# A change to a kernel

A Trainium2 kernel in Tile for eight cores. Each change is traced through the code before it is run; then its result is given, and at the end why.

## The inputs

From the reference program:

~~~python
kernel_name = 'mk_macaron_d1_jaxref_r8_023bc1'
_drawn_inputs = setup_float32
def setup_float32(seed: int=0):
    np.random.seed(seed)
    _w = jnp.asarray
    def _L0_attn_setup():
        import jax, jax.numpy as jnp
        import numpy as np
        KEY_DIM = 16
        key = jax.random.key(0)
        k1, k2, k3, k4, k5 = jax.random.split(key, 5)
        B, N, D, H, KD, VD = (2, 256, 128, 16, 16, 64)
        return {'x': jax.random.normal(k1, (B, N, D), dtype=jnp.float32), 'query_proj': jax.random.normal(k2, (H, KD, D), dtype=jnp.float32) * 0.02, 'key_proj': jax.random.normal(k3, (H, KD, D), dtype=jnp.float32) * 0.02, 'value_proj': jax.random.normal(k4, (H, VD, D), dtype=jnp.float32) * 0.02, 'output_proj': jax.random.normal(k5, (D, H, VD), dtype=jnp.float32) * 0.02}
    _L0_attn_in = _L0_attn_setup()
    def _L0_ffn_setup():
        import jax, jax.numpy as jnp
        import numpy as np
        NS, L, H = (8, 256, 128)
        M, E, K = (512, 8, 2)
        EPS = 1e-09
        key = jax.random.key(0)
        ks = jax.random.split(key, 5)
        s = 0.02
        return {'x': jax.random.normal(ks[0], (NS, L, H), jnp.float32), 'Wr': jax.random.normal(ks[1], (H, E), jnp.float32) * s, 'br': jnp.zeros((E,), jnp.float32), 'W1': jax.random.normal(ks[2], (E, H, M), jnp.float32) * s, 'b1': jnp.zeros((E, M), jnp.float32), 'W2': jax.random.normal(ks[3], (E, M, H), jnp.float32) * s, 'b2': jnp.zeros((E, H), jnp.float32)}
    _L0_ffn_in = _L0_ffn_setup()
    _d = {'L0_attn_x': _L0_attn_in['x'], 'L0_attn_query_proj': _L0_attn_in['query_proj'], 'L0_attn_key_proj': _L0_attn_in['key_proj'], 'L0_attn_value_proj': _L0_attn_in['value_proj'], 'L0_attn_output_proj': _L0_attn_in['output_proj'], 'L0_ffn_Wr': _L0_ffn_in['Wr'], 'L0_ffn_br': _L0_ffn_in['br'], 'L0_ffn_W1': _L0_ffn_in['W1'], 'L0_ffn_b1': _L0_ffn_in['b1'], 'L0_ffn_W2': _L0_ffn_in['W2'], 'L0_ffn_b2': _L0_ffn_in['b2']}
    _x0 = _d['L0_attn_x']
    _d['L0_attn_x'] = jax.random.normal(jax.random.fold_in(jax.random.key(0), 1), (2, 1024, 128), dtype=_x0.dtype)
    del _x0
    return _d
def setup_float32(seed=0):
    import zlib
    import numpy as np
    out = dict(_drawn_inputs(seed))
    spreads = {'L0_ffn_br': (0.0, 0.1), 'L0_ffn_b1': (0.0, 0.469), 'L0_ffn_b2': (0.0, 0.1)}
    factors = {'L0_attn_query_proj': 8.0,
     'L0_attn_key_proj': 8.0,
     'L0_attn_value_proj': 8.0,
     'L0_attn_output_proj': 8.0}
    for name, (base, spread) in spreads.items():
        noise = np.random.default_rng([zlib.crc32(name.encode()), seed]).standard_normal(out[name].shape)
        drawn = base * np.exp(spread * noise) if base else spread * noise
        out[name] = jnp.asarray(drawn.astype(out[name].dtype))
    for name, factor in factors.items():
        out[name] = (out[name] * factor).astype(out[name].dtype)
    return out
def setup_inputs():
    return {k: jnp.asarray(v).astype(jnp.bfloat16) for k, v in setup_float32(0).items()}
~~~

## The kernel

This version passes the check below.

~~~python
from concourse import mybir
import concourse.bass as bass
BF = mybir.dt.bfloat16
F32 = mybir.dt.float32
U32 = mybir.dt.uint32
I32 = mybir.dt.int32
AF = mybir.ActivationFunctionType
OP = mybir.AluOpType
AX = mybir.AxisListType
G = [list(range(8))]
E, H, M = 8, 128, 512
LN_EPS = 1e-5
EPS = 1e-9
Z_LO, Z_HI = 1e-25, 1e32
def input_shard_spec():
    return {"L0_attn_x": ("core_a", ("core_b", "hbm"), None)}
def kernel(tc, ins, outs):
    nc = tc.nc
    V, A, P, T, S = nc.vector, nc.scalar, nc.gpsimd, nc.tensor, nc.sync
    out = outs[0]
    pools = []
    def pool(c):
        pools.append(c)
        return c.__enter__()
    const = pool(tc.sbuf_pool(name="const", bufs=1))
    wk = pool(tc.sbuf_pool(name="wk", bufs=2))
    ep = pool(tc.sbuf_pool(name="ep", bufs=6))
    bigp = pool(tc.psum_pool(name="bigp", bufs=3))
    smp = pool(tc.psum_pool(name="smp", bufs=2))
    def ct(shape, dt, name):
        return const.tile(shape, dt, name=name)
    def big():
        return bigp.tile([128, 1024], F32, name="big")
    def sm(dt=F32):
        return smp.tile([128, 512 if dt == F32 else 1024], dt, name="sm")
    x_sb = ct([128, 2, 128], BF, "x_sb")
    wr_sb = ct([128, E], BF, "wr_sb")
    wr_l = ct([128, E], BF, "wr_l")
    br_b = ct([128, E], BF, "br_b")
    b2_sb = ct([128, H], BF, "b2_sb")
    w1_sb = ct([128, E, M], BF, "w1_sb")
    w1p = ct([128, E, M], BF, "w1p")
    w2_sb = ct([128, E, 4, H], BF, "w2_sb")
    qp_sb = ct([128, 2, 128], BF, "qp_sb")
    kp_sb = ct([128, 2, 128], BF, "kp_sb")
    vp_sb = ct([128, 8, 128], BF, "vp_sb")
    op_sb = ct([128, 1024], BF, "op_sb")
    ident = ct([128, 128], BF, "ident")
    pm = ct([128, 128], BF, "pm")
    mhalf = ct([128, 2], F32, "mhalf")
    iota8 = ct([128, E], F32, "iota8")
    xn1 = ct([128, 2, 128], BF, "xn1")
    xn2 = ct([128, 2, 128], BF, "xn2")
    wepad = ct([128, 2, 128], BF, "wepad")
    wq = ct([128, 2, 128], BF, "wq")
    wkk = ct([128, 4, 128], BF, "wkk")
    wvo = ct([128, 16, 128], BF, "wvo")
    sel = ct([128, 2, 512], BF, "sel")
    wrh = ct([128, E], BF, "wrh")
    wrd = ct([128, E], F32, "wrd")
    wrl = ct([128, E], BF, "wrl")
    wz = ct([128, 512], BF, "wz")
    w1b = ct([128, 3, M], BF, "w1b")
    dum = ct([128, 2], F32, "dum")
    ones = ct([128, 1], BF, "ones")
    ET = mybir.EngineType
    order = tc.manual_schedule(engines={ET.PE, ET.Activation, ET.DVE, ET.Pool, ET.SP})
    order.__enter__()
    V.memset(dum[:], 0.0)
    V.memset(wz[:], 0.0)
    P.memset(ones[:], 1.0)
    V.memset(xn1[:, :, 127:128], 1.0)
    V.memset(b2_sb[:], 0.0)
    V.memset(wepad[:], 0.0)
    P.memset(ident[:], 0.0)
    P.affine_select(ident[:], ident[:], pattern=[[-1, 128]], compare_op=OP.not_equal, fill=1.0, base=0, channel_multiplier=1)
    P.affine_select(pm[:], ident[:], pattern=[[0, 128]], compare_op=OP.not_equal, fill=-1.0, base=-127, channel_multiplier=1)
    P.memset(mhalf[:], -0.5)
    P.iota(iota8[:], pattern=[[1, E]], base=0, channel_multiplier=0, allow_small_or_imprecise_dtypes=True)
    W1 = ins["L0_ffn_W1"].rearrange("e h m -> h e m")
    W2 = ins["L0_ffn_W2"].rearrange("e (p c) h -> p e (c h)", c=4)
    def ld1(lo, hi):
        S.dma_start(out=w1_sb[:, lo:hi, :], in_=W1[:, lo:hi, :])
    def ld2(lo, hi):
        S.dma_start(out=w2_sb[:, lo:hi], in_=W2[:, lo:hi].rearrange("p e (c h) -> p e c h", c=4))
    A.dma_start(out=wr_sb[:], in_=ins["L0_ffn_Wr"][:, :])
    A.dma_start(out=wr_l[:], in_=ins["L0_ffn_Wr"][127:128, :].to_broadcast([128, E]))
    A.dma_start(out=br_b[:], in_=ins["L0_ffn_br"][:].unsqueeze(0).to_broadcast([128, E]))
    A.activation(dum[:, 0:1], dum[:, 0:1], AF.Gelu)
    S.dma_start(out=x_sb[:], in_=ins["L0_attn_x"][0].rearrange("(t p) d -> p t d", p=128))
    ld1(0, 2)
    S.dma_start(out=w1p[127:128, :, :], in_=ins["L0_ffn_b1"][:, :].unsqueeze(0))
    ld1(2, 4)
    S.dma_start(out=w1b[0:127], in_=W1[127:128, 2:5, :].to_broadcast([127, 3, M]))
    ld2(0, 2)
    ld1(4, 6)
    ld2(2, 4)
    ld1(6, 8)
    ld2(4, 6)
    ld2(6, 8)
    S.dma_start(out=b2_sb[0:E, :], in_=ins["L0_ffn_b2"][:, :])
    S.dma_start(out=qp_sb[:], in_=ins["L0_attn_query_proj"].rearrange("a b d -> (a b) d").rearrange("(t p) d -> p t d", p=128))
    S.dma_start(out=kp_sb[:], in_=ins["L0_attn_key_proj"].rearrange("a b d -> (a b) d").rearrange("(t p) d -> p t d", p=128))
    S.dma_start(out=op_sb[:], in_=ins["L0_attn_output_proj"].rearrange("d h v -> d (h v)"))
    S.dma_start(out=vp_sb[:], in_=ins["L0_attn_value_proj"].rearrange("h v d -> (h v) d").rearrange("(t p) d -> p t d", p=128))
    def warm(n, cols=512):
        wt = big()
        for _ in range(n):
            T.matmul(wt[:, 0:cols], wz[:, 0:128], wz[:, 0:cols], start=True, stop=True)
    def filled(n):
        ps = sm()
        for _ in range(n):
            T.matmul(ps[:], wz[:, 0:128], wz[:], start=True, stop=True)
        return ps
    def ln_stats(xs, st, mv):
        for t in range(2):
            V.bn_stats(st[:, t, :], xs[t])
        for t in range(2):
            V.bn_aggr(mv[:, t, :], st[:, t, :])
    def ln_tiles():
        return wk.tile([128, 2, 6], F32, name="st"), wk.tile([128, 2, 2], F32, name="mv")
    def ln_norm(xs, mv, xn, width, xT, meanwhile=None):
        ve = wk.tile([128, 2], F32, name="ve")
        rs = wk.tile([128, 2], F32, name="rs")
        V.tensor_scalar(ve[:], mv[:, :, 1], LN_EPS, None, OP.add)
        P.tensor_tensor(rs[:], ve[:], mhalf[:], OP.pow)
        tp = meanwhile() if meanwhile is not None else None
        if tp is None:
            tp = bigp.tile([128, 2048], BF, name="big")
        for t in range(2):
            V.tensor_scalar(xn[:, t, 0:width], xs[t][:, 0:width], mv[:, t, 0:1], rs[:, t:t + 1], OP.subtract, OP.mult)
            T.transpose(tp[:, t * 128:(t + 1) * 128], xn[:, t, :], ident[:])
        V.tensor_copy(xT[:], tp[:, 0:256])
    def router(xT, we, first):
        lg = sm()
        for t in range(2):
            T.matmul(lg[:, t * E:(t + 1) * E], xT[:, t * 128:(t + 1) * 128], wrh[:], start=True, stop=False)
            T.matmul(lg[:, t * E:(t + 1) * E], xT[:, t * 128:(t + 1) * 128], wrl[:], start=False, stop=True)
        lgs = wk.tile([128, 2, E], F32, name="lgs")
        srt = wk.tile([128, 2, E], F32, name="srt")
        idx = wk.tile([128, 2, E], U32, name="idx")
        dif = wk.tile([128, 2], F32, name="dif")
        th = wk.tile([128, 2], F32, name="th")
        idf = wk.tile([128, 2, 2], F32, name="idf")
        oh = wk.tile([128, 2, 2, E], F32, name="oh")
        f = wk.tile([128, 2, 2], F32, name="f")
        V.tensor_tensor(lgs[:], lg[:, 0:2 * E].rearrange("p (t e) -> p t e", t=2), br_b[:].unsqueeze(1).to_broadcast([128, 2, E]), OP.add)
        for t in range(2):
            V.max(srt[:, t, :], lgs[:, t, :])
        V.tensor_tensor(dif[:], srt[:, :, 0], srt[:, :, 1], OP.subtract)
        first()
        A.activation(th[:], dif[:], AF.Tanh, scale=0.5)
        for t in range(2):
            V.max_index(idx[:, t, :], srt[:, t, :], lgs[:, t, :])
        V.tensor_copy(idf[:], idx[:, :, 0:2])
        V.tensor_tensor(oh[:], iota8[:].unsqueeze(1).unsqueeze(1).to_broadcast([128, 2, 2, E]), idf[:].unsqueeze(3).to_broadcast([128, 2, 2, E]), OP.is_equal)
        c = 0.5 * 0.5 / (1.0 + EPS + EPS * EPS)
        V.tensor_scalar(f[:, :, 0], th[:], c, c, OP.mult, OP.add)
        V.tensor_scalar(f[:, :, 1], th[:], -c, c, OP.mult, OP.add)
        V.tensor_tensor(oh[:], oh[:], f[:].unsqueeze(3).to_broadcast([128, 2, 2, E]), OP.mult)
        V.tensor_tensor(we[:], oh[:, :, 0, :], oh[:, :, 1, :], OP.add)
    def ffn(xT, x, acc, prep, dst, bs):
        we = wk.tile([128, 2, E], F32, name="we")
        hts = {}
        def up(e):
            hp = big()
            for c in range(4):
                T.matmul(hp[:, c * 256:(c + 1) * 256], w1p[:, e, c::4], xT[:], start=True, stop=True)
            hts[e] = hp
        def act(e):
            hT = wk.tile([128, 4, 256], BF, name="hT", bufs=3)
            if e < E - 1:
                A.activation(hT[:].rearrange("p c f -> p (c f)"), hts[e][:], AF.Gelu)
            else:
                for t in range(2):
                    A.activation(hT[:, :, t * 128:(t + 1) * 128], hts[e][:].rearrange("p (c f) -> p c f", c=4)[:, :, t * 128:(t + 1) * 128], AF.Gelu)
            hts[e] = hT
        b2 = {}
        late_a = late_b = None
        def bias2(e):
            if e == bs[0]:
                V.tensor_copy(wepad[:, :, 0:E], we[:])
            elif e == bs[1]:
                tp = bigp.tile([128, 2048], BF, name="big")
                for t in range(2):
                    T.transpose(tp[:, t * 128:(t + 1) * 128], wepad[:, t, :], ident[:])
                b2["weT"] = weT = wk.tile([128, 256], BF, name="weT")
                V.tensor_copy(weT[:], tp[:, 0:256])
            elif e == bs[2]:
                yb = (late_a if e == E - 3 else big())[:, 512:768]
                for t in range(2):
                    T.matmul(yb[:, t * 128:(t + 1) * 128], b2["weT"][:, t * 128:(t + 1) * 128], b2_sb[:], start=True, stop=True)
                V.tensor_tensor(acc[:].rearrange("p t d -> p (t d)"), acc[:].rearrange("p t d -> p (t d)"), yb, OP.add)
        up(0)
        def first():
            act(0)
            up(1)
        router(xT, we, first)
        act(1)
        for e in range(E):
            if e + 2 < E:
                up(e + 2)
                act(e + 2)
            prep(e)
            if e == E - 3:
                late_a = big()
            bias2(e)
            hT = hts[e]
            yp = sm()
            if e < E - 3:
                yp = [yp[:, 0:128], yp[:, 128:256]]
            elif e == E - 3:
                yp = [yp[:, 0:128], late_a[:, 0:128]]
            elif e == E - 2:
                late_b = big()
                yp = [yp[:, 0:128], late_b[:, 0:128]]
            else:
                yp = [yp[:, 0:128], big()[:, 0:128]]
            for t in range(2):
                for c in range(4):
                    T.matmul(yp[t], hT[:, c, t * 128:(t + 1) * 128], w2_sb[:, e, c, :], start=(c == 0), stop=(c == 3))
            for t in range(2):
                V.scalar_tensor_tensor((dst if e == E - 1 else acc)[:, t, :], yp[t], we[:, t, e:e + 1], (acc if e else x)[:, t, :], OP.mult, OP.add)
    def prep1(e, eng):
        wp = sm()
        T.matmul(wp[:], pm[:], w1_sb[:, e, :], start=True, stop=True)
        (eng.copy if eng is A else eng.tensor_copy)(w1p[0:127, e, :], wp[0:127, :])
    warm(8)
    acc1 = ct([128, 2, 128], F32, "acc1")
    x1 = ct([128, 2, 128], F32, "x1")
    xT1 = ct([128, 256], BF, "xT1")
    st, mv = ln_tiles()
    xs1 = [x_sb[:, 0, :], x_sb[:, 1, :]]
    ln_stats(xs1, st, mv)
    prep1(0, A)
    def wr_prep():
        P.tensor_tensor(wrd[:], wr_sb[:], wr_l[:], OP.subtract)
        P.tensor_copy(wrh[:], wrd[:])
        P.tensor_tensor(wrl[:], wrd[:], wrh[:], OP.subtract)
    ln_norm(xs1, mv, xn1, 127, xT1, wr_prep)
    prep1(1, A)
    for e in range(2, 5):
        P.tensor_tensor(w1p[0:127, e, :], w1_sb[0:127, e, :], w1b[0:127, e - 2, :], OP.subtract)
    P.memset(wkk[:], 0.0)
    P.memset(sel[:], 0.0)
    for t in range(2):
        P.tensor_copy(sel[:, t, t * 128:(t + 1) * 128], ident[:])
    woT = ct([128, 8, 128], BF, "woT")
    def attn_w(src, dst, q):
        tp = bigp.tile([128, 2048], BF, name="big")
        for t in range(2):
            T.transpose(tp[:, t * 128:(t + 1) * 128], src[:, t, :], ident[:])
        if q:
            dv = dst[:].rearrange("p a (b k) -> p (a b) k", k=16)
            sv = tp[:, 0:256].rearrange("p (k b) -> p b k", k=16)
            return lambda: V.tensor_copy(dv, sv)
        dv = dst[:].rearrange("p (a v) (s u k) -> p a v s u k", v=2, u=2, k=16)
        sv = tp[:, 0:256].rearrange("p (a s v k) -> p a v s k", a=2, v=2, k=16)
        def copy():
            for v in range(2):
                V.tensor_copy(dv[:, :, v, :, v, :], sv[:, :, v])
        return copy
    def prep(e):
        if e in (0, 2):
            es_ = (5,) if e == 0 else (6, 7)
            wp = big()
            for i, k in enumerate(es_):
                T.matmul(wp[:, i * M:(i + 1) * M], pm[:], w1_sb[:, k, :], start=True, stop=True)
            V.tensor_copy(w1p[0:127, es_[0]:es_[-1] + 1, :].rearrange("p e m -> p (e m)"), wp[0:127, 0:len(es_) * M])
    ffn(xT1, x_sb, acc1, prep, x1, (1, 3, 4))
    A.activation(dum[:, 1:2], dum[:, 0:1], AF.Exp)
    tp = bigp.tile([128, 2048], BF, name="big")
    for j in range(8):
        T.transpose(tp[:, j * 128:(j + 1) * 128], op_sb[:, j * 128:(j + 1) * 128], ident[:])
    A.copy(woT[:], tp[:, 0:1024].rearrange("p (i d) -> p i d", i=8))
    late = [attn_w(kp_sb, wkk, False), attn_w(qp_sb, wq, True)]
    pid = [nc.tensor.partition_id()]
    filled(1)
    xT2 = ct([128, 256], BF, "xT2")
    xs2 = [x1[:, 0, :], x1[:, 1, :]]
    st, mv = ln_tiles()
    ln_stats(xs2, st, mv)
    rest = []
    def mid():
        for c in late:
            c()
        w = [sm(), sm(), None]
        tp = bigp.tile([128, 2048], BF, name="big")
        w[2] = big()
        for i in range(8):
            for half in range(2):
                dst = w[half][:, i * 128:(i + 1) * 128] if i < 4 else w[2][:, half * 512 + i * 128 - 512:half * 512 + i * 128 - 384]
                T.matmul(dst, vp_sb[half * 64:half * 64 + 64, i, :], woT[half * 64:half * 64 + 64, i, :], start=True, stop=True)
        def piece(half, Gi):
            src = w[2][:, half * 512:half * 512 + 512] if Gi else w[half][:]
            A.copy(wvo[:, Gi * 8 + half * 4:Gi * 8 + half * 4 + 4, :].rearrange("p s d -> p (s d)"), src)
        piece(0, 0)
        piece(1, 0)
        piece(0, 1)
        rest.append(lambda: piece(1, 1))
        return tp
    ln_norm(xs2, mv, xn2, 128, xT2, mid)
    x1b = ct([128, 2, 128], BF, "x1b")
    allx = ct([128, 8, 256], BF, "allx")
    with tc.collective(replica_groups=G, shared_outs=[allx[:]], sems=1) as cc:
        (r,) = cc.sems
        n = cc.remote_dma_broadcast_einops(allx[:], xT2[:], remote_sem=r, repeat="R p f -> S p R f")
        cc.wait_inc(r, n, acquire=[allx[:]])
    kT = ct([128, 4, 256], BF, "kT")
    qa = ct([128, 2, 512], BF, "qa")
    qm = ct([128, 2, 512], BF, "qm")
    vv = ct([128, 2, 16, 128], BF, "vv")
    P.tensor_copy(x1b[:], x1[:])
    def tok(i):
        if i == 0:
            return xT2[:]
        return allx[:, bass.ds((pid[0] // 4) * 4 + (pid[0] + i) % 4, 1), :].rearrange("p a f -> p (a f)")
    def kproj(g, n=1, fill=0):
        ps = filled(fill)
        for i in range(n):
            T.matmul(ps[:, i * 256:(i + 1) * 256], wkk[:, g + i, :], xT2[:], start=True, stop=True)
        V.tensor_copy(kT[:, g:g + n, :].rearrange("p a f -> p (a f)"), ps[:, 0:n * 256])
    def qproj(Gi, dst, lo, srcs, eng=V, fill=0):
        ps = filled(fill)
        n = len(srcs) * 256
        for i, src in enumerate(srcs):
            T.matmul(ps[:, i * 256:(i + 1) * 256], wq[:, Gi, :], tok(src), start=True, stop=True)
        (eng.copy if eng is A else eng.tensor_copy)(dst[:, Gi, lo:lo + n], ps[:, 0:n])
    def vproj(t, g, fill=0):
        ps = filled(fill)
        T.matmul(ps[:], xT2[:, t * 128:(t + 1) * 128], wvo[:, 4 * g:4 * g + 4, :].rearrange("p a d -> p (a d)"), start=True, stop=True)
        V.tensor_copy(vv[:, t, 4 * g:4 * g + 4, :].rearrange("p a d -> p (a d)"), ps[:])
    def vproj2(g):
        ps = big()
        for t in range(2):
            T.matmul(ps[:, t * 512:(t + 1) * 512], xT2[:, t * 128:(t + 1) * 128], wvo[:, 4 * g:4 * g + 4, :].rearrange("p a d -> p (a d)"), start=True, stop=True)
        V.tensor_copy(vv[:, :, 4 * g:4 * g + 4, :].rearrange("p t a d -> p t (a d)"), ps[:].rearrange("p (t a) -> p t a", t=2))
    def kqproj():
        ps = big()
        for i in range(2):
            T.matmul(ps[:, i * 256:(i + 1) * 256], wkk[:, 2 + i, :], xT2[:], start=True, stop=True)
        V.tensor_copy(kT[:, 2:4, :].rearrange("p a f -> p (a f)"), ps[:, 0:512])
    def qm1():
        ps = big()
        for i, src in enumerate((1, 2)):
            T.matmul(ps[:, i * 256:(i + 1) * 256], wq[:, 1, :], tok(src), start=True, stop=True)
        V.tensor_copy(qm[:, 1, :], ps[:, 0:512])
    def qproj2():
        ps = big()
        for i, src in enumerate((0, 3, 1, 2)):
            T.matmul(ps[:, i * 256:(i + 1) * 256], wq[:, 1, :], tok(src), start=True, stop=True)
        V.tensor_copy(qa[:, 1, :], ps[:, 0:512])
        V.tensor_copy(qm[:, 1, :], ps[:, 512:1024])
    oT = ct([128, 8, 128], BF, "oT")
    zall = ct([128, 4, 2, 4], F32, "zall")
    rall = ct([128, 4, 2, 4], F32, "rall")
    es = [ct([128, 2, 4, 1024], BF, f"es{g}") for g in range(4)]
    vzs = {}
    acc = []
    def popn(n):
        for _ in range(n):
            av(*order_av.pop(0))
    def score(dst, g, t, hh, rhs):
        r = slice(hh * 32, hh * 32 + 32)
        T.matmul(dst, kT[r, g, t * 128:(t + 1) * 128], rhs[r], start=True, stop=True, tile_position=(hh * 32, 0))
    def quad_ox(g, lo, um):
        sp = [big(), big()]
        for hs in ((0, 1), (2, 3)) if um else ((0, 1, 2, 3),):
            for t in range(2):
                for hh in hs:
                    c = (hh % 2) * 512 + t * 256
                    score(sp[hh // 2][:, c:c + 256], g, t, hh, qa[:, g // 2, lo:lo + 256])
        for u in range(2):
            A.activation(es[g][:, :, u * 2:u * 2 + 2, lo:lo + 256].rearrange("p t i n -> p i t n"), sp[u][:].rearrange("p (i t n) -> p i t n", i=2, t=2), AF.Exp, scale=0.25)
    def quad_m(g, t, um):
        sp = [big(), big()]
        for hh in range(4):
            score(sp[hh // 2][:, (hh % 2) * 512:(hh % 2) * 512 + 512], g, t, hh, qm[:, g // 2, :])
        for u in range(2):
            A.activation(es[g][:, t, u * 2:u * 2 + 2, 512:1024], sp[u][:].rearrange("p (i n) -> p i n", i=2), AF.Exp, scale=0.25)
    def quad_h(g, t, um):
        sp = [big(), big()]
        for hh in range(4):
            if hh == 2:
                popn(um)
            score(sp[hh // 2][:, (hh % 2) * 512:(hh % 2) * 512 + 512], g, t, hh, qa[:, g // 2, :])
        for u in range(2):
            A.activation(es[g][:, t, u * 2:u * 2 + 2, 0:512], sp[u][:].rearrange("p (i n) -> p i n", i=2), AF.Exp, scale=0.25)
    def pair(g, t, u, um):
        lo = 0
        sp = [big(), big()]
        parts = ((lo, qa[:, g // 2, lo:512]), (512, qm[:, g // 2, :]))
        for k, (i, (c, rhs)) in enumerate([(i, p) for i in range(2) for p in parts] if um else [(i, p) for p in parts for i in range(2)]):
            if k == 2:
                popn(um)
            score(sp[i][:, c:512 if c < 512 else 1024], g, t, u * 2 + i, rhs)
        for i in range(2):
            hh = u * 2 + i
            A.activation(es[g][:, t, hh, lo:1024], sp[i][:, lo:1024], AF.Exp, scale=0.25, accum_out=zall[:, g, t, hh:hh + 1])
    def zsum(g, t, u):
        h0 = u * 2
        if g < 3:
            for hh in (h0, h0 + 1):
                junk = ep.tile([128, 1024], BF, name="junk", bufs=2)
                V.tensor_scalar(junk[:], es[g][:, t, hh, :], 1.0, 0.0, OP.mult, OP.add, accum_out=zall[:, g, t, hh:hh + 1])
        V.reciprocal(rall[:, g, t, h0:h0 + 2], zall[:, g, t, h0:h0 + 2])
        for hh in (h0, h0 + 1):
            vz = vzs[g, t, hh] = ep.tile([128, 128], BF, name="vz", bufs=16)
            (V if (g, t) == (3, 1) else P).tensor_scalar(vz[:], vv[:, t, g * 4 + hh, :], rall[:, g, t, hh:hh + 1], 1.0, OP.mult, OP.mult)
    def open_acc():
        acc.extend([sm(), sm()])
        for tt in range(2):
            T.matmul(acc[0][:], x1b[:, tt, :], sel[:, tt, :], start=(tt == 0), stop=False, skip_group_check=True)
    def fillz(n):
        for _ in range(n):
            T.matmul(acc[0][:], wz[:, 0:128], wz[:], start=False, stop=False, skip_group_check=True)
    def av(g, t, hh, half):
        T.matmul(acc[half][:], vzs[g, t, hh][:], es[g][:, t, hh, half * 512:half * 512 + 512], start=(half == 1 and (g, t, hh) == (0, 0, 0)), stop=((g, t, hh) == (3, 1, 3)), skip_group_check=True)
    steps = [("o", 0), ("x", 0), ("m", 0, 0), ("m", 0, 1), ("h", 1, 0), ("m", 1, 0), ("h", 1, 1), ("m", 1, 1), ("h", 2, 0), ("m", 2, 0), ("h", 2, 1), ("m", 2, 1), ("p", 3, 0, 0), ("p", 3, 0, 1), ("p", 3, 1, 0), ("p", 3, 1, 1)]
    acts = {
        0: [(kproj, 1), (qproj, 0, qa, 256, [3], V, 1), (qproj, 0, qm, 0, [1, 2])],
        1: [(vproj, 0, 1), (vproj, 1, 1)],
        2: [(kproj, 2, 2), (qproj, 1, qa, 0, [0, 3], V), (qproj, 1, qm, 0, [1, 2])],
        3: ["z", (open_acc,), (fillz, 3)],
        9: [3, (vproj2, 2), "z"],
        11: [4, (vproj2, 3), "z"],
    }
    midpops = {10: 2, 12: 2}
    umajor = {0}
    zlist = {}
    for q, st_ in enumerate(steps):
        if st_[0] == "m":
            zlist[q + 1] = [st_[1:] + (0,), st_[1:] + (1,)]
        elif st_[0] == "p":
            zlist.setdefault(q + 1, []).append(st_[1:])
    pops = {4: 4, 5: 4, 6: 4, 7: 4, 8: 5, 10: 3, 12: 4, 13: 4, 14: 5, 15: 5}
    order_av = [(g, t, hh, half) for g, t in ((0, 0), (0, 1), (1, 0), (1, 1), (2, 0), (2, 1), (3, 0), (3, 1)) for hh in range(4) for half in range(2)]
    kproj(0, 1, 1)
    qproj(0, qa, 0, [0], A)
    rest[0]()
    vproj2(0)
    for q, st_ in enumerate(steps):
        if st_[0] in "ox":
            quad_ox(st_[1], 256 * (st_[0] == "x"), q in umajor)
        elif st_[0] == "h":
            quad_h(st_[1], st_[2], midpops.get(q, 0))
        elif st_[0] == "m":
            quad_m(st_[1], st_[2], q in umajor)
        else:
            pair(*st_[1:], midpops.get(q, 0))
        for p in acts.get(q, ("z", pops.get(q, 0))):
            if p == "z":
                for z in zlist.get(q, ()):
                    zsum(*z)
            elif isinstance(p, int):
                for _ in range(p):
                    av(*order_av.pop(0))
            else:
                p[0](*p[1:])
    zsum(3, 1, 1)
    zc = wk.tile([128, 32], F32, name="zc")
    zok = wk.tile([128, 32], BF, name="zok")
    flag = wk.tile([1, 1], I32, name="flag")
    za = zall[:].rearrange("p g t h -> p (g t h)")
    V.tensor_scalar(zc[:], za, Z_LO, Z_HI, OP.max, OP.min)
    V.tensor_tensor(zok[:], zc[:], za, OP.is_equal)
    for a in order_av[:-4]:
        av(*a)
    cnt = big()
    T.matmul(cnt[0:1, 0:32], ones[:], zok[:], start=True, stop=True)
    V.tensor_reduce(flag[:], cnt[0:1, 0:32], AX.X, OP.min)
    for a in order_av[-4:]:
        av(*a)
    okv = nc.values_load(flag[:], engines=[ET.PE, ET.Activation, ET.DVE, ET.Pool, ET.SP], min_val=0, max_val=128, skip_runtime_bounds_check_because="a count of 128 partitions")
    with tc.If(okv < 128, preferred_fallthrough_block=False):
        for a in acc:
            T.matmul(a[:], wz[:, 0:128], wz[:], start=True, stop=False, skip_group_check=True)
        for tt in range(2):
            T.matmul(acc[0][:], x1b[:, tt, :], sel[:, tt, :], start=False, stop=False, skip_group_check=True)
        mx = wk.tile([128, 4], F32, name="mx")
        ex = ct([128, 1024], BF, "ex")
        vx = ct([128, 128], BF, "vx")
        kf = kT[:].rearrange("p g n -> p (g n)")
        vf = vv[:].rearrange("p t a d -> p (t a d)")
        qf = [q[:].rearrange("p a n -> p (a n)") for q in (qa, qm)]
        kz = [ct([128, 128], BF, f"kz{hh}") for hh in range(4)]
        for k in kz:
            V.memset(k[:], 0.0)
        sp = big()
        with tc.For_i(0, 8) as i:
            for hh in range(4):
                r = slice(hh * 32, hh * 32 + 32)
                V.tensor_copy(kz[hh][r, :], kf[r, bass.ds(i * 128, 128)])
                for k, lo in enumerate((0, 512)):
                    T.matmul(sp[:, lo:lo + 512], kz[hh][:], qf[k][:, bass.ds((i // 4) * 512, 512)], start=True, stop=True)
                V.tensor_reduce(mx[:, 0:1], sp[:], AX.X, OP.max)
                V.tensor_scalar(mx[:, 1:2], mx[:, 0:1], -0.25, None, OP.mult)
                A.activation(ex[:], sp[:], AF.Exp, bias=mx[:, 1:2], scale=0.25, accum_out=mx[:, 2:3])
                V.reciprocal(mx[:, 3:4], mx[:, 2:3])
                V.tensor_scalar(vx[:], vf[:, bass.ds((i % 2) * 2048 + (i // 2) * 512 + hh * 128, 128)], mx[:, 3:4], 1.0, OP.mult, OP.mult)
                T.matmul(acc[0][:], vx[:], ex[:, 0:512], start=False, stop=False, skip_group_check=True)
                T.matmul(acc[1][:], vx[:], ex[:, 512:1024], start=False, stop=False, skip_group_check=True)
        for a in acc:
            T.matmul(a[:], wz[:, 0:128], wz[:], start=False, stop=True, skip_group_check=True)
    V.tensor_copy(oT[:, :, 0:64], acc[0][:].rearrange("p (f s) -> p s f", s=8))
    A.copy(oT[:, :, 64:128], acc[1][:].rearrange("p (f s) -> p s f", s=8))
    A.activation(dum[:, 0:1], dum[:, 1:2], AF.Gelu)
    rx = ct([128, 8, 128], BF, "rx")
    with tc.collective(replica_groups=G, shared_outs=[rx[:]], sems=1) as cc:
        (r,) = cc.sems
        n = cc.remote_dma_broadcast_einops(rx[:], oT[:], remote_sem=r, rearrange="R p S f -> S p R f")
        cc.wait_inc(r, n, acquire=[rx[:]])
    acc2 = ct([128, 2, 128], F32, "acc2")
    y_sb = ct([128, 2, 128], BF, "y_sb")
    xT3 = ct([128, 256], BF, "xT3")
    st, mv = ln_tiles()
    warm(7)
    x2p = [sm(), sm()]
    for b in range(2):
        for c in range(4):
            for r4 in range(4):
                i = (0, 2, 3, 1)[(c - r4) % 4]
                T.matmul(x2p[b][c * 32:c * 32 + 32, 0:128], rx[:, b * 4 + r4, i * 32:i * 32 + 32], ident[:], start=(r4 == 0), stop=(r4 == 3), tile_position=(0, c * 32), skip_group_check=True)
    warm(8)
    ln_stats([x2p[0][:, 0:128], x2p[1][:, 0:128]], st, mv)
    for b in range(2):
        A.copy(acc2[:, b, :], x2p[b][:, 0:128])
    ln_norm([acc2[:, 0, :], acc2[:, 1, :]], mv, xn1, 127, xT3)
    ffn(xT3, acc2, acc2, lambda e: None, y_sb, (0, 2, 3))
    ally = ct([128, 2, 8, 128], BF, "ally")
    with tc.collective(replica_groups=G, shared_outs=[ally[:]], sems=2) as cc:
        for b in range(2):
            n = cc.remote_dma_broadcast_einops(ally[:, b], y_sb[:, b, :], remote_sem=cc.sems[b], repeat="R p d -> S p R d")
        for b in range(2):
            cc.wait_inc(cc.sems[b], n, acquire=[ally[:, b]])
    for b in range(2):
        (S if b == 0 else A).dma_start(out=out[b].rearrange("(p r) d -> p r d", r=8), in_=ally[:, b, :, :])
    order.__exit__(None, None, None)
    for c in reversed(pools):
        c.__exit__(None, None, None)
~~~

## The check

Each version is built for the chip and then run in the instruction-level simulator with its race detector on. The run must end, and the outputs must be finite and agree with the reference within bounds. A version can fail by a data race, a semaphore race, a deadlock, NaN or inf, wrong values, a read of memory that it has not written, or a refusal by the build. The simulator fills memory that was never written with NaN and refuses most reads of bytes that still belong to an earlier tile. Tile gives a tile its slot at its first write; tiles of one tag take their slots in the order in which the code first writes them, while other ready work may be reordered; a deadlock over slots is found when the kernel is built. The race detector takes semaphore waits and drains, with what follows from them, as order. Queue order serves between TensorE's matmuls and transposes, except in the row-tile case below; on another engine it does not order a compute instruction's write after an earlier compute instruction's read, whatever the distance. It also counts as data races, when nothing orders them, two engines on one PSUM bank and 32-partition quadrant, reads included; two matmuls from different row tiles of one tiling mode into one bank and quadrant; and two Pool instructions in which different Q7 cores both read or both write the same 16 partitions, the cores being counted from each operand's start partition. A wait on an engine's compute instruction covers its earlier compute instructions. Most reads of SBUF or PSUM bytes last written under another tensor's name are refused, padding included.

## Change 1, to the kernel above

~~~diff
--- before.py
+++ after.py
@@ -372,6 +372,11 @@
                     score(sp[hh // 2][:, c:c + 256], g, t, hh, qa[:, g // 2, lo:lo + 256])
         for u in range(2):
             A.activation(es[g][:, :, u * 2:u * 2 + 2, lo:lo + 256].rearrange("p t i n -> p i t n"), sp[u][:].rearrange("p (i t n) -> p i t n", i=2, t=2), AF.Exp, scale=0.25)
+    def quad_y(g, t):
+        sp = big()
+        for hh in range(4):
+            score(sp[:, hh * 256:hh * 256 + 256], g, t, hh, qa[:, g // 2, 256:512])
+        A.activation(es[g][:, t, :, 256:512], sp[:].rearrange("p (i n) -> p i n", i=4), AF.Exp, scale=0.25)
     def quad_m(g, t, um):
         sp = [big(), big()]
         for hh in range(4):
@@ -399,7 +404,7 @@
             A.activation(es[g][:, t, hh, lo:1024], sp[i][:, lo:1024], AF.Exp, scale=0.25, accum_out=zall[:, g, t, hh:hh + 1])
     def zsum(g, t, u):
         h0 = u * 2
-        if g < 3:
+        if (g, t) != (3, 1):
             for hh in (h0, h0 + 1):
                 junk = ep.tile([128, 1024], BF, name="junk", bufs=2)
                 V.tensor_scalar(junk[:], es[g][:, t, hh, :], 1.0, 0.0, OP.mult, OP.add, accum_out=zall[:, g, t, hh:hh + 1])
@@ -416,16 +421,18 @@
             T.matmul(acc[0][:], wz[:, 0:128], wz[:], start=False, stop=False, skip_group_check=True)
     def av(g, t, hh, half):
         T.matmul(acc[half][:], vzs[g, t, hh][:], es[g][:, t, hh, half * 512:half * 512 + 512], start=(half == 1 and (g, t, hh) == (0, 0, 0)), stop=((g, t, hh) == (3, 1, 3)), skip_group_check=True)
-    steps = [("o", 0), ("x", 0), ("m", 0, 0), ("m", 0, 1), ("h", 1, 0), ("m", 1, 0), ("h", 1, 1), ("m", 1, 1), ("h", 2, 0), ("m", 2, 0), ("h", 2, 1), ("m", 2, 1), ("p", 3, 0, 0), ("p", 3, 0, 1), ("p", 3, 1, 0), ("p", 3, 1, 1)]
+    steps = [("o", 0), ("y", 0, 0), ("m", 0, 0), ("y", 0, 1), ("m", 0, 1), ("h", 1, 0), ("m", 1, 0), ("h", 1, 1), ("m", 1, 1), ("h", 2, 0), ("m", 2, 0), ("h", 2, 1), ("m", 2, 1), ("h", 3, 0), ("m", 3, 0), ("p", 3, 1, 0), ("p", 3, 1, 1)]
     acts = {
         0: [(kproj, 1), (qproj, 0, qa, 256, [3], V, 1), (qproj, 0, qm, 0, [1, 2])],
-        1: [(vproj, 0, 1), (vproj, 1, 1)],
-        2: [(kproj, 2, 2), (qproj, 1, qa, 0, [0, 3], V), (qproj, 1, qm, 0, [1, 2])],
-        3: ["z", (open_acc,), (fillz, 3)],
-        9: [3, (vproj2, 2), "z"],
-        11: [4, (vproj2, 3), "z"],
+        1: [(vproj, 0, 1)],
+        2: [(vproj, 1, 1), (kproj, 2, 2), (qproj, 1, qa, 0, [0, 3], V)],
+        3: ["z", (open_acc,), (fillz, 1)],
+        4: [(fillz, 2)],
+        6: [4, (qm1,), "z"],
+        8: [3, (vproj2, 2), "z"],
+        12: [3, (vproj2, 3), "z"],
     }
-    midpops = {10: 2, 12: 2}
+    midpops = {7: 1, 9: 2, 13: 2}
     umajor = {0}
     zlist = {}
     for q, st_ in enumerate(steps):
@@ -433,7 +440,7 @@
             zlist[q + 1] = [st_[1:] + (0,), st_[1:] + (1,)]
         elif st_[0] == "p":
             zlist.setdefault(q + 1, []).append(st_[1:])
-    pops = {4: 4, 5: 4, 6: 4, 7: 4, 8: 5, 10: 3, 12: 4, 13: 4, 14: 5, 15: 5}
+    pops = {5: 4, 7: 4, 9: 3, 10: 5, 11: 5, 13: 3, 14: 5, 15: 4, 16: 4}
     order_av = [(g, t, hh, half) for g, t in ((0, 0), (0, 1), (1, 0), (1, 1), (2, 0), (2, 1), (3, 0), (3, 1)) for hh in range(4) for half in range(2)]
     kproj(0, 1, 1)
     qproj(0, qa, 0, [0], A)
@@ -442,6 +449,8 @@
     for q, st_ in enumerate(steps):
         if st_[0] in "ox":
             quad_ox(st_[1], 256 * (st_[0] == "x"), q in umajor)
+        elif st_[0] == "y":
+            quad_y(st_[1], st_[2])
         elif st_[0] == "h":
             quad_h(st_[1], st_[2], midpops.get(q, 0))
         elif st_[0] == "m":
~~~

### Trace

1. The hunks, in order.
 - `quad_y(g, t)` is new. It takes one `big()` tile of tag `big` ([128,1024] F32, 4096 bytes a partition, two PSUM banks), issues four `score` matmuls at columns `hh * 256`, and one Exp into `es[g][:, t, :, 256:512]`.
 - `zsum` now runs the `junk` sums for (3,0) as well, writing `zall[:, 3, 0, hh]`.
 - `steps` replaces `("x", 0)` by two `y` steps and the two `p` steps of (3,0) by `h` and `m`. There are now 17 steps.
 - `acts` is re-spread, and `qm1` now fills `qm[:, 1, :]`.
 - `midpops` and `pops` are renumbered.
 - The loop dispatches `"y"`.

2. Step indices: 0 o; 1 y(0,0); 2 m(0,0); 3 y(0,1); 4 m(0,1); 5 h(1,0); 6 m(1,0); 7 h(1,1); 8 m(1,1); 9 h(2,0); 10 m(2,0); 11 h(2,1); 12 m(2,1); 13 h(3,0); 14 m(3,0); 15 and 16 p(3,1,·). So `zlist` holds 3:(0,0), 5:(0,1), 7:(1,0), 9:(1,1), 11:(2,0), 13:(2,1), 15:(3,0), 16:(3,1,0), and 17:(3,1,1), which the explicit `zsum(3, 1, 1)` serves.

3. Do the reads of `quad_y` have writers? Its moving operand is `qa[:, 0, 256:512]`, written at act 0 by `qproj, 0, qa, 256, [3]`. The stationary operand is `kT[r, 0, t*128:...]`, written by `kproj(0, 1, 1)` before the loop. Both come under their own names before step 1. The Exp reads `sp` as [128,4,256] into a [128,4,256] slice, so shapes agree. ScalarE may read PSUM and write SBUF.

4. Which banks do the four scores hit? `score(sp[:, hh * 256:hh * 256 + 256], ...)`: 256 F32 are 1024 bytes and a bank is 2 KiB.
 - hh=0: bytes 0..1023, bank 0 of the tile.
 - hh=1: bytes 1024..2047, bank 0 again.
 - hh=2: bytes 2048..3071, bank 1.
 - hh=3: bytes 3072..4095, bank 1 again.

 And the row tiles? `score` has `r = slice(hh * 32, hh * 32 + 32)` and `tile_position=(hh * 32, 0)`. Thus hh=0 runs in rows 0..31 and hh=1 in rows 32..63, both with 128 output columns, writing partitions 0..127, which is all four quadrants. Two different row tiles of one tiling mode therefore write one bank and the same quadrants, consecutively.

5. Does anything order hh=0 before hh=1? Both are TensorE instructions, and both become ready from the same `kT` and `qa` writes and the same slot release. No instruction on another engine lies between them, and the columns are disjoint, so no data passes through another engine. Queue order is all that remains. The Trainium skill (PSUM page) states that different row tiles may not access one bank at the same time, that software must synchronise them, and that such pairs raised the collision error or gave wrong sums when measured. The TensorE page says matmuls in distinct row groups run concurrently, starts about 4 ns apart. The stated check excludes row tiles from queue order and counts this pair as a data race.

6. Is the layout really new? In `quad_ox`, `c = (hh % 2) * 512 + t * 256` with `sp[hh // 2]` gives each hh a bank of its own; the pair that shares a bank is t=0 and t=1 of one hh, one row tile. `quad_m` and `quad_h` put hh at `(hh % 2) * 512` over two tiles, again one bank per hh. `pair` gives each head its own tile `sp[i]`. Only `quad_y` mixes heads within a bank, so step 4 stands. It repeats for hh=2 and 3, and again at step 3 of the schedule.

7. Could the `start=True` clearing matter too? hh=1 clears the bits of bank 0 after hh=0 wrote, but data remain and no later matmul accumulates there. Values would be correct if the writes were ordered.

8. Remaining places: the pops. `av` counts: q5 4; q6 8; q7 one mid-pop plus 4, 13; q8 16; q9 18 then 21; q10 26; q11 31; q12 34; q13 36 then 39; q14 44; q15 48; q16 52. Twelve remain for the tail. Entries 8.. need (0,1), made at q5; 16.. need (1,0), made at q7, first used in the mid-pop of q9; 24.. need (1,1), q9, used at q10; 32.. need (2,0), q11, used at q12; 40.. need (2,1), q13, used at q14; 48.. need (3,0), q15, used at q16. Each `vzs` key exists in time.

9. Could the `vz` slots block? There are 16. At q11 the fifth group of four replaces (0,0), whose pops ended at q6; at q13 the sixth replaces (0,1), ended at q8; at q15 (1,0), entries 16..23, ended at q10; the (3,1) vz replace (1,1), entries 24..31, ended at q12. No cycle.

10. Tag `sm` has two slots, and the two tiles of `open_acc` take both: `acc[0]` at q3, `acc[1]` at its first `av`, in q5. Later projections `qm1` and `vproj2` use `big()`; `vproj(1, 1)`, `kproj(2, 2)` and `qproj` are at act 2, before it. `big` is used up to two tiles at a time out of three. No deadlock shows.

11. Late operands: `qm[:, 1, :]` is written at q6 and first read by m(2,0) at q10. `qa[:, 1]` and `kT[:, 2:4]` come at q2, with first use at q9. `vv` of group 1 comes at q1 and q2 for `zsum` at q7; group 2 at q8 for q11; group 3 at q12 for q15. `zall[:, 3, 0, :]` now comes from the `junk` sums, over es columns 0..511 from h and 512..1023 from m, both complete by step 14. All closed.

12. Weighing: schedule, slots and operands hold, and the arithmetic alone would agree. The fault met first is in `quad_y(0, 0)` at step 1: heads 0 and 1, row tiles 0 and 32, write one bank and its quadrants with nothing but queue order between them. It does not depend on data or on a lucky schedule. The forecast is a data race on PSUM.

Verdict before the run: it fails with a data race (chance of passing: 3 in 100).

### Result

The version failed with a data race.

~~~text
concourse.bass_interp.WorkerRaceCondition: Worker process crashed during simulation: 1 (exit code 1), 3 (exit code 1), 4 (exit code 1), 5 (exit code 1), 6 (exit code 1), 7 (exit code 1), 8 (exit code 1)
Worker 1 raised bass_rust.PsumBankConflict: PSUM bank conflict (core 0): PE WRITE(big_530) and the earlier PE WRITE(big_530) both use PSUM bank 2, partitions 0-31, and nothing orders them: the earlier instruction is PE instruction #338 and engine PE is only synchronized with PE instructions through #332. PSUM collision: two Tensor Engine matmuls from different row tiles (stationary operands at SBUF partitions 0 and 32, tiling mode 32x128) write the same PSUM bank quadrant (partitions 0-127 and 0-127) without ordering. The PE array runs different row tiles of one tiling mode concurrently; on tr [cut]
Prior Instruction I-531 :  PE Matmult wait:S[DVE_88]>=61 out=[dt.float32@big_530_set:[[1024, 128], [1, 256]]] in=[dt.bfloat16@qa_484_set+256:[[1024, 32], [1, 256]], dt.bfloat16@kT_483_set:[[1024, 32], [1, 128]]] start_tensor_calc=True stop_tensor_calc=True tile_size=(32, 128) tile_position=(0, 0) ldweights=False  layer=timed_kernel
Current Instruction I-532 :  PE Matmult out=[dt.float32@big_530_set+256:[[1024, 128], [1, 256]]] in=[dt.bfloat16@qa_484_set+33024:[[1024, 32], [1, 256]], dt.bfloat16@kT_483_set+32768:[[1024, 32], [1, 128]]] start_tensor_calc=True stop_tensor_calc=True tile_size=(32, 128) tile_position=(32, 0) ldweights=False  layer=timed_kernel
Prior Instruction Traceback:
File "kernel.py", line 453, in kernel
quad_y(st_[1], st_[2])
File "kernel.py", line 378, in quad_y
score(sp[:, hh * 256:hh * 256 + 256], g, t, hh, qa[:, g // 2, 256:512])
File "kernel.py", line 365, in score
T.matmul(dst, kT[r, g, t * 128:(t + 1) * 128], rhs[r], start=True, stop=True, tile_
~~~

## Trying a fix

Steps 4 and 5 found this fault. I-531 and I-532 are hh=0 and hh=1 of `quad_y(0, 0)`: columns 0 and 256 of `big_530`, both in PSUM bank 2, from row tiles 0 and 32. A repair must give each head its own bank, as `quad_m` does.

~~~diff
--- before.py
+++ after.py
@@ -374,8 +374,9 @@
             A.activation(es[g][:, :, u * 2:u * 2 + 2, lo:lo + 256].rearrange("p t i n -> p i t n"), sp[u][:].rearrange("p (i t n) -> p i t n", i=2, t=2), AF.Exp, scale=0.25)
     def quad_y(g, t):
-        sp = big()
+        sp = [big(), big()]
         for hh in range(4):
-            score(sp[:, hh * 256:hh * 256 + 256], g, t, hh, qa[:, g // 2, 256:512])
-        A.activation(es[g][:, t, :, 256:512], sp[:].rearrange("p (i n) -> p i n", i=4), AF.Exp, scale=0.25)
+            score(sp[hh // 2][:, (hh % 2) * 512:(hh % 2) * 512 + 256], g, t, hh, qa[:, g // 2, 256:512])
+        for u in range(2):
+            A.activation(es[g][:, t, u * 2:u * 2 + 2, 256:512], sp[u][:].rearrange("p (i n) -> p i n", i=2)[:, :, 0:256], AF.Exp, scale=0.25)
     def quad_m(g, t, um):
         sp = [big(), big()]
~~~

Four heads now write four banks, and both Exp calls read only the written 256 columns of each bank. A reused `big` slot waits for its earlier reader, which orders old row tiles before new ones. Two tiles out of three slots match `quad_m`, so no slot cycle arises. The recounted pops, `vz` slots, `zsum` operands and the late `qm1` hold. What remains is a fault that the early stop at step 1 hid. Chance of passing: 91 in 100.

The patched version passed the check.

The passing run confirms the cure, though nothing was run on a chip: the conflict is gone, and no second fault appeared in the rest of the change. The patch keeps the split by `t` and gives up the one-tile, one-Exp form: each `quad_y` call now takes two `big()` tiles and half of each bank stays unused. "A repair must give each head its own bank" is too strong: a semaphore wait between the two heads would also order them.

## Why change 1 failed

Queue order does not order matmuls of different row tiles of one tiling mode on one bank and quadrant; the stated check and the PSUM page of the Trainium skill both say so. Before the change, `(hh % 2) * 512` in `quad_ox` gave each head its own bank of a tile. A chip would be harmed too: the PSUM page measured error 1004 for such writes at 4 or more columns, and here there are 256.

The trace in hindsight. Steps 4 and 5 decided it, and step 6 rightly contrasts the older layouts, which keep one head per bank. Recounting the pops gives 52 made in the loop and 12 left, as step 8 says; the slot reuse of step 9 also holds. The failing version was built and reached the simulator, which bears out that the `vzs` keys of step 8 exist and that steps 9 and 10 hide no slot deadlock. That run stopped at the conflict. The patched version, with the same steps, acts and pops, ran to the end with agreeing outputs, which bears out the operand claims of step 11. The claim in steps 7 and 12 that the values of the unpatched `quad_y` alone would agree stays untested.

To carry over. When matmuls of one tiling mode but different row `tile_position` values write PSUM, compute the bank of each output slice in bytes and check that two row tiles never share a bank and quadrant unless a wait or an explicit drain, or what follows from them, orders them.
